# Decoder layer with latent attention, mixed self/cross attention and routed experts

A Trainium2 kernel in raw Bass, and a series of changes to it. Each change is traced through the code, then its result is given.

The kernel runs a decoder layer in stages: latent attention, projections for a second attention over self and context keys, that attention in `mixed_attention`, then routing and experts. `mixed_attention` makes 32 steps, one per batch and group of four heads, with K = 2 buffer sets; while the tensor engine makes the scores and values of step `it`, it also makes a list of small jobs for the next step's row maxima and for the output sums. Each job takes one of three `pM` slots, each one PSUM bank; the tensor engine raises `job_done`, and the vector engine reads the slot and raises `job_read`. The maxima are collected in `negm`, transposed by the "turn" jobs, copied to `mT`, and sent by the sync queue's `row` into row 96 of `qs` or `qc`, so that the score product subtracts them. Explicit semaphores order the engines, with the job thresholds computed from `first_job`, `turned` and `before`.

## The inputs

The reference program's inputs, by name, type and shape:

~~~text
x: float32 [8, 512, 256]
ctx_512: float32 [8, 1601, 128]
L0_attn_Wq: float32 [256, 16, 64]
L0_attn_Wkv_down: float32 [256, 64]
L0_attn_Wk_up: float32 [64, 16, 64]
L0_attn_Wv_up: float32 [64, 16, 64]
L0_attn_Wout: float32 [16, 64, 256]
L0_xattn_Wk: float32 [256, 256]
L0_xattn_bk: float32 [256]
L0_xattn_Wq: float32 [256, 256]
L0_xattn_bq: float32 [256]
L0_xattn_Wv: float32 [256, 256]
L0_xattn_bv: float32 [256]
L0_xattn_Wck: float32 [128, 256]
L0_xattn_bck: float32 [256]
L0_xattn_Wcq: float32 [256, 256]
L0_xattn_bcq: float32 [256]
L0_xattn_Wcv: float32 [128, 256]
L0_xattn_bcv: float32 [256]
L0_xattn_Wp: float32 [256, 256]
L0_xattn_bp: float32 [256]
L0_ffn_router_w: float32 [8, 256]
L0_ffn_router_b: float32 [8]
L0_ffn_experts_inter: float32 [7, 256, 1024]
L0_ffn_experts_out: float32 [7, 1024, 256]
~~~

## The kernel

This version passes the check below. Parts that the changes do not touch are left out, as marked.

~~~python
from contextlib import ExitStack
import concourse.bass as bass
from concourse import mybir
F32 = mybir.dt.float32
F32R = mybir.dt.float32r
BF16 = mybir.dt.bfloat16
I32 = mybir.dt.int32
U32 = mybir.dt.uint32
ALU = mybir.AluOpType
ACT = mybir.ActivationFunctionType
AX = mybir.AxisListType
P = 128
B, S, D = 8, 512, 256
DC = D // P
TT = S // P
H0, HD, LD = 16, 64, 64
PAIRS = H0 // 2
H1, HW = 16, 16
QUADS = H1 // 4
SC, CW = 1601, 128
SCP = SC + 1
CT = -(-SC // P)
LAST = SC - (CT - 1) * P
CH = TT + CT
NE, NX, FI = 8, 7, 1024
FC = FI // P
CAP = (B * S) // NE
SLOTS = NX * CAP
ROW = D + 4
FAR = 65536
WEIGHT_SLOTS = 2
MASKED = -1e30
EPS = 1e-5
RSQRT_SEED = 0x5F3759DF
KCOLS = [(0, 400), (400, 400), (800, 400), (1200, 402)]
class Resources:
    def __init__(self, nc, ctx):
        self.nc, self.ctx = nc, ctx
    def sb(self, name, shape, dt):
        return self.ctx.enter_context(self.nc.sbuf_tensor(name, shape, dt))
    def ps(self, name, shape, dt=F32):
        return self.ctx.enter_context(self.nc.psum_tensor(name, shape, dt))
    def sem(self, name):
        return self.ctx.enter_context(self.nc.semaphore(name))
class Chain:
    def __init__(self, engine, sem, first, passed=None):
        self.engine, self.sem, self.first, self.n, self.passed = engine, sem, first, 0, passed
    def link(self, ins, apart=False):
        self.n += 1
        ins.then_inc(self.sem, 1)
        self.engine.wait_ge(self.sem, self.first + self.n)
        if apart:
            self.engine.sem_inc(self.passed, 1)
def at_least(engine, sem, value):
    if not isinstance(value, int) or value > 0:
        engine.wait_ge(sem, value)
def wait_apart(engine, passed, sem, value):
    engine.wait_ge(sem, value)
    engine.sem_inc(passed, 1)
def batches(engine, body):
    body(0)
    with engine.Fori(1, B) as b:
        body(b)
def slotted_steps(engine, count, slots, body):
    for n in range(slots):
        body(n, n, slots)
    with engine.Fori(1, count // slots - 1) as m:
        for k in range(slots):
            body(m * slots + k, k, slots)
    for k in range(slots):
        body(count - slots + k, k, slots - 1 - k)
LN_LINKS = 14
# ... lines 73 to 96 left out
def ln_work(r, tag):
    return {"stats": r.sb(f"stats_{tag}", [P, TT, 6], F32), "mv": r.sb(f"mv_{tag}", [P, TT, 2], F32),
            "var": r.sb(f"var_{tag}", [P, TT], F32), "rstd": r.sb(f"rstd_{tag}", [P, TT], F32),
            "newton": r.sb(f"newton_{tag}", [P, TT], F32)}
def transpose_tokens(nc, xn, ident, pT):
    for d in range(DC):
        for t in range(TT):
            last = nc.tensor.transpose(pT[:, d, t * P:(t + 1) * P], xn[:, t, d * P:(d + 1) * P], ident[:, :])
    return last
# ... lines 106 to 234 left out
def latent_stage(nc, g, i):
    with ExitStack() as ctx:
# ... lines 237 to 239 left out
        K = 2
# ... lines 241 to 256 left out
        JOBS = PAIRS + 1
        HALF = PAIRS // 2
        @block.sync
        def _(sp):
            def load_x(b):
                sp.dma_start(x[:, :, :], i["x"][b].rearrange("(t p) d -> p t d", p=P)).then_inc(x_in, 16)
# ... lines 263 to 287 left out
            def norm(b):
                chain = Chain(dve, chain_s, b * LN_LINKS, passed)
                dve.wait_ge(x_in, b * 16 + 16)
                at_least(dve, tr_done, b)
                layer_norm(nc, chain, x, xn, w).then_inc(xn_ready, 1)
# ... lines 293 to 308 left out
        def _(act):
            def turned(b, k):
                act.wait_ge(tr_done, b + 1)
                for d in range(DC):
                    nc.scalar.activation(xnT[k][:, d, :], pT[:, d, :], ACT.Copy).then_inc(xnT_ready, 1)
# ... lines 314 to 327 left out
        def _(pe):
            def turn(b):
                pe.wait_ge(xn_ready, b + 1)
                at_least(pe, xnT_ready, b * DC)
                transpose_tokens(nc, xn, g["ident"], pT).then_inc(tr_done, 1)
# ... lines 333 to 354 left out
def latent_attention(nc, g):
    with ExitStack() as ctx:
        r = Resources(nc, ctx)
        K = 4
        q1 = [r.sb(f"b_q1_{k}", [P, 2, S], F32R) for k in range(K)]
        R = 96
# ... lines 361 to 378 left out
        STEPS = B * PAIRS
        MJ = 2 * TT + 1
        LOADS = 6
        PIECES = 4
        def is_first(it):
            return isinstance(it, int) and it == 0
        def steps(engine, body):
            slotted_steps(engine, STEPS, K, body)
        @block.sync
        def _(sp):
            def load(it, k):
# ... lines 390 to 393 left out
                sp.dma_start(v[k][:, :, :], g["lat_v"][it // PAIRS]).then_inc(loaded[k], 16)
            def row(it, k):
                sp.wait_ge(mT_ready, it + 1)
                sp.dma_start(q2[k][R:R + 1, :, :].bitcast(F32), mT[k][:, :].bitcast(F32)).then_inc(row_in[k], 16)
# ... lines 398 to 401 left out
            def body(it, k, follow):
                if follow >= 3:
                    at_least(sp, pv_done, it * TT)
                    load(it + 3, (k + 3) % K)
                if follow >= 2:
                    row(it + 2, (k + 2) % K)
# ... lines 408 to 410 left out
            def body(it, k, follow):
                pool.wait_ge(rec_done, PIECES * it + PIECES)
                at_least(pool, stored[k], (it // K) * 16)
                nc.gpsimd.tensor_tensor(z[k][:, :], y[k % 2][:, 0, :], rec[k % 2][:, :], ALU.mult).then_inc(z_ready, 1)
                pool.wait_ge(z_ready, it + 1)
                pool.dma_start(g["z0"][it], z[k][:, :]).then_inc(stored[k], 16)
# ... lines 417 to 420 left out
        def _(dve):
# ... lines 422 to 424 left out
            last.then_inc(ones_set, 1)
            def read_max(it, k, j):
                slot = (k * MJ + j) % 2
                dve.wait_ge(max_mm, it * MJ + j + 1)
                if j < 2 * TT:
                    nc.vector.tensor_reduce(negm[k][:, j:j + 1], pM[:, slot, 0:P * (j % TT + 1)], AX.X, ALU.max,
                                            negate=True).then_inc(max_red, 1)
                else:
                    nc.vector.tensor_copy(mT[k][:, :], pM[0:2 * TT, slot, 0:P]).then_inc(mT_ready, 1)
            def reciprocals(it, k, piece):
                if piece == 0:
                    dve.wait_ge(y_ready, it + 1)
                part = slice(piece * S // PIECES, (piece + 1) * S // PIECES)
                nc.vector.reciprocal(rec[k % 2][:, part], y[k % 2][:, 1, part]).then_inc(rec_done, 1)
# ... lines 439 to 441 left out
            def body(it, k, follow):
                for j in range(MJ):
                    if follow >= 2:
                        read_max(it + 2, (k + 2) % K, j)
                    if not is_first(it) and j >= MJ - PIECES:
                        reciprocals(it - 1, k - 1, j - (MJ - PIECES))
# ... lines 448 to 452 left out
            def copy_sums(it, k):
                act.wait_ge(pv_done, it * TT + TT)
                at_least(act, z_ready, it - 1)
                nc.scalar.activation(y[k % 2][:, :, :], pY[:, :, :], ACT.Copy).then_inc(y_ready, 1)
            def body(it, k, follow):
                for j in range(TT):
                    act.wait_ge(st_done, it * TT + j + 1)
                    nc.scalar.activation(prob[:, j, :, P * j:S], pS[:, j % 2, :, P * j:S], ACT.Exp, scale=HD ** -0.5).then_inc(exp_done, 1)
                    if j == 1 and not is_first(it):
                        copy_sums(it - 1, k - 1)
# ... lines 463 to 465 left out
        def _(pe):
            def max_job(it, k, j):
# ... lines 468 to 470 left out
                if not (isinstance(it, int) and it == 0 and j < 2):
                    if j >= 2:
                        pe.wait_ge(max_red, it * (MJ - 1) + j - 1)
                    elif j == 1:
                        pe.wait_ge(mT_ready, it)
                    else:
                        pe.wait_ge(max_red, it * (MJ - 1))
                if j < 2 * TT:
                    h, t = j // TT, j % TT
                    nc.tensor.matmul(pM[:, slot, 0:P * (t + 1)], q1[k][:, h, t * P:(t + 1) * P], k1[k][:, 0:P * (t + 1)],
                                     start=True, stop=False)
                    nc.tensor.matmul(pM[:, slot, P * t:P * (t + 1)], g["identb"][:, :], g["mask_n"][:, :],
                                     start=False, stop=True).then_inc(max_mm, 1)
                else:
                    pe.wait_ge(max_red, it * (MJ - 1) + MJ - 1)
                    nc.tensor.transpose(pM[0:2 * TT, slot, 0:P], negm[k][:, :], g["ident"][:, :]).then_inc(max_mm, 1)
            for n in range(2):
                for j in range(MJ):
# ... lines 489 to 512 left out
            def body(it, k, follow):
                made = 0
                def some(n):
                    nonlocal made
                    for j in range(made, min(made + n, MJ if follow >= 2 else 0)):
                        max_job(it + 2, (k + 2) % K, j)
                    made += n
                for j in range(TT):
                    scores(it, k, j, some)
                    if j >= 2:
                        values(it, k, j - 2)
                    elif not is_first(it):
                        values(it - 1, k - 1, j + 2)
                    if j == 1:
                        some(1)
# ... lines 528 to 530 left out
def cross_stage(nc, g, i):
    with ExitStack() as ctx:
# ... lines 533 to 555 left out
        jobs += [("key", m, n) for m in range(DC) for n in range(4)]
        jobs += [("cval", n) for n in range(-(-CT // 2))]
        jobs += [("split", t, m) for t in range(3) for m in range(DC)]
        jobs += [("val", n) for n in range(TT // 2)]
        NJ = len(jobs)
        kinds = {"ctx": ("ctx",), "split": ("key", "split"), "value": ("cval", "val")}
        def count(kind, upto):
            return sum(1 for q in jobs[:upto] if q[0] in kinds[kind])
        NCTX, NSPL, NVAL = (count(n, NJ) for n in ("ctx", "split", "value"))
        NCOL = [(0, 400), (400, 400), (800, 400), (1200, 401)]
        NKEY, NCV = sum(q[0] == "key" for q in jobs), sum(q[0] == "cval" for q in jobs)
        def freed(engine, b, n):
            kind = jobs[n][0]
            if kind == "ctx":
                engine.wait_ge(ctr, b * NCTX + count("ctx", n + 1))
            elif kind in ("key", "split"):
                engine.wait_ge(low, b * NSPL + count("split", n + 1))
            else:
                engine.wait_ge(vals, b * NVAL + count("value", n + 1))
        @block.sync
        def _(sp):
            def load_context(b):
                sp.dma_start(c[:, 0:CT - 1, :], i["ctx"][b, 0:(CT - 1) * P].rearrange("(t p) d -> p t d", p=P)).then_inc(c_in, 16)
                sp.dma_start(c[0:LAST, CT - 1, :], i["ctx"][b, (CT - 1) * P:SC]).then_inc(c_in, 16)
            def load_z(b):
                sp.dma_start(z[:, :, :], g["z0"][bass.ds(b * PAIRS, PAIRS)].rearrange("q p n -> p q n")).then_inc(z_in, 16)
            def load_x(b):
                sp.dma_start(x[:, :, :], i["x"][b].rearrange("(t p) d -> p t d", p=P)).then_inc(x_in, 16)
# ... lines 584 to 614 left out
            with sp.Fori(0, B - 1) as b:
                batch(b, True)
            batch(B - 1, False)
            sp.wait_ge(keys_out, B * 64)
            sp.wait_ge(cvals_out, B * 32 * QUADS)
# ... lines 620 to 623 left out
        def _(pool):
            nc.gpsimd.memset(vx[:, :, :, HW:2 * HW], 1.0).then_inc(ones_set, 1)
        @block.scalar
        def _(act):
            def batch(b):
                for n, job in enumerate(jobs):
                    if job[0] == "ctx":
                        if n == 0:
                            at_least(act, job_done, b * NJ)
                        at_least(act, job_done, b * NJ + n + 1)
                        lo, hi = job[1] * 512, min(SC, job[1] * 512 + 512)
                        nc.scalar.activation(cT[:, lo:hi], pJ[:, n % 4, 0:hi - lo], ACT.Copy).then_inc(ctr, 1)
                    if job == ("split", 0, 0):
# ... lines 637 to 639 left out
                    if job[0] in ("key", "split"):
# ... lines 641 to 645 left out
                        if job[0] == "key":
                            lo, wd = NCOL[job[2]]
                            dst, src, bias = ch[:, job[1], lo:lo + wd], pJ[:, n % 4, 0:wd], g["bias_col"][:, 3, job[1]:job[1] + 1]
                        else:
                            dst, src, bias = sh[:, job[1], job[2], :], pJ[:, n % 4, :], g["bias_col"][:, job[1], job[2]:job[2] + 1]
                        nc.scalar.activation(dst, src, ACT.Identity, bias=bias).then_inc(high, 1)
            batches(act, batch)
        @block.vector
        def _(dve):
            dve.wait_ge(ones_set, 1)
            def batch(b):
                chain = Chain(dve, chain_s, b * (LN_LINKS + 1), passed)
                def norm():
# ... lines 659 to 666 left out
                    layer_norm(nc, chain, x, xn, w).then_inc(xn_ready, 1)
                for n, job in enumerate(jobs):
                    if n == 4:
                        norm()
                    if job[0] in ("key", "split"):
                        at_least(dve, high, b * NSPL + count("split", n + 1))
                        if job[0] == "key":
                            lo, wd = NCOL[job[2]]
                            dst, hi_, src, bias = (cl[:, job[1], lo:lo + wd], ch[:, job[1], lo:lo + wd], pJ[:, n % 4, 0:wd],
                                                   g["bias_col"][:, 3, job[1]:job[1] + 1])
                        else:
                            dst, hi_, src, bias = (sl[:, job[1], job[2], :], sh[:, job[1], job[2], :], pJ[:, n % 4, :],
                                                   g["bias_col"][:, job[1], job[2]:job[2] + 1])
                        nc.vector.scalar_tensor_tensor(out=dst, in0=src, scalar=bias, in1=hi_.bitcast(F32),
                                                       op0=ALU.add, op1=ALU.subtract).then_inc(low, 1)
                    if job[0] in ("cval", "val"):
                        if job[1] == 0:
                            done, each = (cvals_out, 32) if job[0] == "cval" else (vals_out, 16)
                            at_least(dve, done, b * each * QUADS)
                        at_least(dve, job_done, b * NJ + n + 1)
                        for a in range(2):
                            tile = 2 * job[1] + a
                            if job[0] == "cval" and tile >= CT:
                                continue
                            rows = LAST if job[0] == "cval" and tile == CT - 1 else P
                            at, row = (tile + TT, 1) if job[0] == "cval" else (tile, 0)
                            last = nc.vector.tensor_tensor(
                                vx[0:rows, at, :, 0:HW], pJ[0:rows, n % 4, a * D:(a + 1) * D].rearrange("p (h n) -> p h n", h=H1),
                                g["bias_row"][0:rows, row, :].rearrange("p (h n) -> p h n", h=H1), ALU.add)
                        last.then_inc(vals, 1)
            batches(dve, batch)
        @block.tensor
        def _(pe):
            def batch(b):
                for n, job in enumerate(jobs):
                    if n >= 4:
                        freed(pe, b, n - 4)
                    if n == 0:
                        at_least(pe, c_in, b * 32 + 32)
                        at_least(pe, low, b * NSPL)
                        at_least(pe, vals, b * NVAL)
                    slot = pJ[:, n % 4, :]
                    if job[0] == "ctx":
                        for q in range(4):
                            t = job[1] * 4 + q
                            if t < CT:
                                rows = P if t < CT - 1 else LAST
                                last = nc.tensor.transpose(slot[:, q * P:q * P + rows], c[0:rows, t, :], g["ident"][0:rows, 0:rows])
                        last.then_inc(job_done, 1)
                    if n == 3:
# ... lines 717 to 723 left out
                    if job[0] == "key":
                        at_least(pe, ctr, b * NCTX + NCTX)
                        lo, wd = NCOL[job[2]]
                        nc.tensor.matmul(slot[:, 0:wd], g["xWck"][:, job[1] * P:(job[1] + 1) * P], cT[:, lo:lo + wd],
                                         start=True, stop=True).then_inc(job_done, 1)
                    if job[0] == "cval":
                        for a in range(2):
                            t = 2 * job[1] + a
                            if t < CT:
                                rows = P if t < CT - 1 else LAST
                                last = nc.tensor.matmul(slot[0:rows, a * D:(a + 1) * D], cT[:, t * P:t * P + rows], g["xWcv"][:, :],
                                                        start=True, stop=True)
                        last.then_inc(job_done, 1)
# ... lines 737 to 741 left out
                    if job[0] == "split":
                        wt = g[("xWq", "xWk", "xWcq")[job[1]]]
                        for d in range(DC):
                            last = nc.tensor.matmul(slot, wt[:, d, job[2] * P:(job[2] + 1) * P], xnT[:, d, :],
                                                    start=d == 0, stop=d == DC - 1)
                        last.then_inc(job_done, 1)
                    if job[0] == "val":
                        for a in range(2):
                            t = 2 * job[1] + a
                            for d in range(DC):
                                last = nc.tensor.matmul(slot[:, a * D:(a + 1) * D], xnT[:, d, t * P:(t + 1) * P], g["xWv"][:, d, :],
                                                        start=d == 0, stop=d == DC - 1)
                        last.then_inc(job_done, 1)
            batches(pe, batch)
def mixed_attention(nc, g):
    with ExitStack() as ctx:
        r = Resources(nc, ctx)
        K = 2
        R = 96
# ... lines 761 to 765 left out
        part = [r.sb(f"d_part_{k}", [P, 4 * TT, 4], F32) for k in range(K)]
        negm = [r.sb(f"d_negm_{k}", [P, 8 * TT], F32) for k in range(K)]
        mT = [r.sb(f"d_mT_{k}", [4 * TT, 2, P], F32R) for k in range(K)]
        z = [r.sb(f"d_z_{k}", [P, TT * 4, HW], F32) for k in range(K)]
        prob = r.sb("d_prob", [P, 2, 4, S], F32)
        y = r.sb("d_y", [P, 2, S], F32)
        rec = r.sb("d_rec", [P, 2, TT * 4], F32)
        mean = r.sb("d_mean", [P, TT * 4, HW], F32)
        RING = 3
        pM = r.ps("d_pM", [P, RING, S])
        pS = r.ps("d_pS", [P, 2, 2, S])
        pY = r.ps("d_pY", [P, S])
        in_self, in_cross, in_v, self_row, cross_row, stored = (
            [r.sem(f"d_{n}_{k}") for k in range(K)] for n in ("in_self", "in_cross", "in_v", "self_row", "cross_row", "stored"))
        job_done, job_read, comb = (r.sem(n) for n in ("d_job_done", "d_job_read", "d_comb"))
        self_set, cross_set = ([r.sem(f"d_{n}_{k}") for k in range(K)] for n in ("self_set", "cross_set"))
        st_done, exp_done, pv_done, y_ready, rec_done, mean_done, z_part = (r.sem(n) for n in (
            "d_st_done", "d_exp_done", "d_pv_done", "d_y_ready", "d_rec_done", "d_mean_done", "d_z_part"))
        block = ctx.enter_context(nc.Block())
        STEPS = B * QUADS
        SELF, NK = 4 * TT, len(KCOLS)
        MAXIMA = ([("self", n) for n in range(SELF)] + [("turn", 0)]
                  + [("cross", n) for n in range(SELF * NK)] + [("turn", 1)])
        MJ = len(MAXIMA)
        EARLY, LATE = 8, 44
        def is_first(it, n=0):
            return isinstance(it, int) and it == n
        def step_jobs(first, last):
            jobs = list(MAXIMA) if not last else []
            if not first:
                jobs.insert(min(EARLY, len(jobs)), ("sums", 1))
            jobs.insert(min(LATE, len(jobs)), ("sums", 0))
            return jobs
        def first_job(it):
            return MJ if is_first(it) else MJ - 1 + (MJ + 2) * it
        def turned(it, which):
            return first_job(it) + step_jobs(is_first(it), False).index(("turn", which)) + 1
        def before(it, n):
            if n >= RING:
                return RING
            jobs_before = MJ if is_first(it) else MJ + 1 if is_first(it, 1) else MJ + 2
            return n + jobs_before - max(m for m in range(jobs_before) if m % RING == n)
        def steps(engine, body):
            slotted_steps(engine, STEPS, K, body)
        @block.sync
        def _(sp):
            def stack(dst, parts, it, sem):
                for row, src in enumerate(parts):
                    sp.dma_start(dst[row * HW:(row + 1) * HW, :, :].bitcast(F32), src[it].rearrange("(h d) n -> d h n", h=4)).then_inc(sem, 16)
            def load_self(it, k):
                stack(qs[k], [g["s1h"][0], g["s1h"][0], g["s1l"][0], g["s1l"][0]], it, in_self[k])
                stack(ks[k], [g["s1h"][1], g["s1l"][1], g["s1h"][1], g["s1l"][1]], it, in_self[k])
            def load_cross(it, k):
                stack(qc[k], [g["s1h"][2], g["s1h"][2], g["s1l"][2], g["s1l"][2]], it, in_cross[k])
                stack(kc[k], [g["c1h"], g["c1l"], g["c1h"], g["c1l"]], it, in_cross[k])
            def load_v(it, k):
                sp.dma_start(v[k][:, 0:CH - 1, :], g["v1"][it][:, 0:CH - 1]).then_inc(in_v[k], 16)
                sp.dma_start(v[k][0:LAST, CH - 1, :], g["v1"][it][0:LAST, CH - 1]).then_inc(in_v[k], 16)
            def row(k, which):
                q, done = ((qs, self_row), (qc, cross_row))[which]
                sp.dma_start(q[k][R:R + 1, :, :].bitcast(F32), mT[k][:, which, :].bitcast(F32)).then_inc(done[k], 16)
            for n in range(K):
                load_self(n, n)
                load_cross(n, n)
                load_v(n, n)
            sp.wait_ge(job_read, MJ)
            row(0, 0)
            row(0, 1)
            def body(it, k, follow):
                if follow >= 2:
                    sp.wait_ge(st_done, it * 2 * CH + 2 * TT)
                    load_self(it + 2, k)
                if follow >= 1:
                    sp.wait_ge(job_read, turned(it, 0))
                    row(1 - k, 0)
                    sp.wait_ge(job_read, turned(it, 1))
                    row(1 - k, 1)
                if follow >= 2:
                    sp.wait_ge(st_done, it * 2 * CH + 2 * CH)
                    load_cross(it + 2, k)
                    sp.wait_ge(pv_done, it * CH + CH)
                    load_v(it + 2, k)
            steps(sp, body)
        def fill(engine, stack, k, value, done):
            engine.memset(stack[k][4 * HW:R + int(value), :, :].bitcast(F32), value).then_inc(done[k], 1)
        @block.gpsimd
        def _(pool):
            fill(nc.gpsimd, kc, 0, 1.0, cross_set)
            fill(nc.gpsimd, qs, 1, 0.0, self_set)
            fill(nc.gpsimd, ks, 1, 1.0, self_set)
            fill(nc.gpsimd, qc, 1, 0.0, cross_set)
            fill(nc.gpsimd, kc, 1, 1.0, cross_set)
            def body(it, k, follow):
                pool.wait_ge(z_part, 2 * it + 2)
                pool.dma_start(g["z1"][it], z[k][:, :, :].rearrange("p a b -> p (a b)")).then_inc(stored[k], 16)
            steps(pool, body)
            for k in range(K):
                pool.wait_ge(stored[k], 16 * STEPS // K)
        @block.vector
        def _(dve):
            fill(nc.vector, qs, 0, 0.0, self_set)
            fill(nc.vector, ks, 0, 1.0, self_set)
            fill(nc.vector, qc, 0, 0.0, cross_set)
            def read_max(k, kind, n, number, slot):
                dve.wait_ge(job_done, number + 1)
                if kind == "self":
                    nc.vector.tensor_reduce(negm[k][:, n:n + 1], pM[:, slot, 0:P * (n % TT + 1)], AX.X, ALU.max,
                                            negate=True).then_inc(job_read, 1)
                elif kind == "cross":
                    nc.vector.tensor_reduce(part[k][:, n // NK, n % NK:n % NK + 1], pM[:, slot, 0:KCOLS[n % NK][1]], AX.X,
                                            ALU.max, negate=True).then_inc(job_read, 1)
                    if n == SELF * NK - 1:
                        dve.wait_ge(job_read, number + 1)
                        nc.vector.tensor_reduce(negm[k][:, SELF:2 * SELF], part[k][:, :, :], AX.X, ALU.min).then_inc(comb, 1)
                else:
                    nc.vector.tensor_copy(mT[k][:, n, :], pM[0:SELF, slot, 0:P]).then_inc(job_read, 1)
            def read_sums(it, k, cross, number, slot):
                sums = pM[:, slot, :].rearrange("p (a b) -> p a b", b=2 * HW)
                dve.wait_ge(job_done, number + 1)
                nc.vector.reciprocal(rec[:, cross, :], sums[:, :, HW]).then_inc(rec_done, 1)
                dve.wait_ge(rec_done, 2 * it + cross + 1)
                factor = rec[:, cross, :].unsqueeze(2).broadcast_to([P, TT * 4, HW])
                if not cross:
                    at_least(dve, stored[k], it // K * 16)
                    nc.vector.tensor_tensor(z[k][:, :, :], sums[:, :, 0:HW], factor, ALU.mult).then_inc(job_read, 1)
                    dve.wait_ge(job_read, number + 1)
                    dve.sem_inc(z_part, 1)
                else:
                    nc.vector.tensor_tensor(mean[:, :, :], sums[:, :, 0:HW], factor, ALU.mult).then_inc(job_read, 1)
                    dve.wait_ge(job_read, number + 1)
                    nc.vector.tensor_tensor(z[k][:, :, :], z[k][:, :, :], mean[:, :, :], ALU.add).then_inc(z_part, 1)
            for number, (kind, n) in enumerate(MAXIMA):
                read_max(0, kind, n, number, number % RING)
            def body(it, k, follow):
                for n, (kind, m) in enumerate(step_jobs(is_first(it), follow == 0)):
                    number, slot = first_job(it) + n, n % RING
                    if kind != "sums":
                        read_max(1 - k, kind, m, number, slot)
                    else:
                        read_sums(it - m, 1 - k if m else k, m, number, slot)
            steps(dve, body)
            n = len(step_jobs(False, True))
            read_sums(STEPS - 1, (STEPS - 1) % K, 1, first_job(STEPS - 1) + n, n % RING)
        def chunk(c):
            if c < TT:
                return 0, c, c * P, P
            return 1, c - TT, 0, P if c < CH - 1 else LAST
        @block.scalar
        def _(act):
            def copy_sums(it, cross):
                act.wait_ge(pv_done, it * CH + (CH if cross else TT))
                at_least(act, z_part, 2 * it - 1 + cross)
                nc.scalar.activation(y[:, cross, :], pY[:, :], ACT.Copy).then_inc(y_ready, 1)
            def body(it, k, follow):
                for c in range(CH):
                    _, _, lo, n = chunk(c)
                    for a in range(2):
                        act.wait_ge(st_done, (it * CH + c) * 2 + a + 1)
                        nc.scalar.activation(prob[0:n, (k * CH + c) % 2, 2 * a:2 * a + 2, lo:S], pS[0:n, a, :, lo:S], ACT.Exp,
                                             scale=HW ** -0.5).then_inc(exp_done, 1)
                    if c == 0 and not is_first(it):
                        copy_sums(it - 1, 1)
                    if c == TT:
                        copy_sums(it, 0)
# ... lines 930 to 932 left out
        def _(pe):
            def slot_read(it, n, number):
                at_least(pe, job_read, number - before(it, n) + 1)
            def make_max(it, k, kind, n, number, slot):
                if kind == "self":
                    if n == 0:
                        pe.wait_ge(self_set[k], 2)
                        pe.wait_ge(in_self[k], (it // K) * 128 + 128)
                    h, t = n // TT, n % TT
                    nc.tensor.matmul(pM[:, slot, 0:P * (t + 1)], qs[k][0:R, h, t * P:(t + 1) * P], ks[k][0:R, h, 0:P * (t + 1)],
                                     start=True, stop=False)
                    nc.tensor.matmul(pM[:, slot, P * t:P * (t + 1)], g["identb"][:, :], g["mask_n"][:, :],
                                     start=False, stop=True).then_inc(job_done, 1)
                elif kind == "cross":
                    if n == 0:
                        pe.wait_ge(cross_set[k], 2)
                        pe.wait_ge(in_cross[k], (it // K) * 128 + 128)
                    (lo, w), h, t = KCOLS[n % NK], n // NK // TT, n // NK % TT
                    nc.tensor.matmul(pM[:, slot, 0:w], qc[k][0:R, h, t * P:(t + 1) * P], kc[k][0:R, h, lo:lo + w],
                                     start=True, stop=True).then_inc(job_done, 1)
                elif n == 0:
                    pe.wait_ge(job_read, number)
                    nc.tensor.transpose(pM[0:SELF, slot, 0:P], negm[k][:, 0:SELF], g["ident"][:, :]).then_inc(job_done, 1)
                else:
                    pe.wait_ge(comb, it + 1)
                    nc.tensor.transpose(pM[0:SELF, slot, 0:P], negm[k][:, SELF:2 * SELF], g["ident"][:, :]).then_inc(job_done, 1)
            def make_sums(it, cross, slot):
                pe.wait_ge(y_ready, 2 * it + cross + 1)
                for t in range(TT):
                    last = nc.tensor.transpose(pM[:, slot, t * P:(t + 1) * P], y[:, cross, t * P:(t + 1) * P], g["ident"][:, :])
                last.then_inc(job_done, 1)
            for n, (kind, m) in enumerate(MAXIMA):
                if n >= RING:
                    pe.wait_ge(job_read, n - RING + 1)
                make_max(0, 0, kind, m, n, n % RING)
            def values(it, k, c):
                cross, j, lo, n = chunk(c)
                if c == 0:
                    pe.wait_ge(in_v[k], (it // K) * 32 + 32)
                if j == 0:
                    at_least(pe, y_ready, 2 * it + cross)
                pe.wait_ge(exp_done, (it * CH + c) * 2 + 2)
                for h in range(4):
                    last = nc.tensor.matmul(pY[32 * h:32 * h + 32, lo:S], v[k][0:n, c, 32 * h:32 * h + 32],
                                            prob[0:n, (k * CH + c) % 2, h, lo:S], start=j == 0, stop=c in (TT - 1, CH - 1))
                last.then_inc(pv_done, 1)
            def body(it, k, follow):
                jobs = step_jobs(is_first(it), follow == 0)
                shares, made = 5 * CH - 3, 0
                def jobs_upto(share):
                    nonlocal made
                    upto = min(len(jobs), -(-len(jobs) * share // shares)) if follow else (share >= shares // 2) + (share > 8)
                    for n in range(made, min(upto, len(jobs))):
                        kind, m = jobs[n]
                        number = first_job(it) + n
                        slot_read(it, n, number)
                        if kind != "sums":
                            make_max(it + 1, 1 - k, kind, m, number, n % RING)
                        else:
                            make_sums(it - m, m, n % RING)
                    made = max(made, upto)
                share = 0
                for c in range(CH):
                    cross, j, lo, n = chunk(c)
                    keys, qry = (kc, qc) if cross else (ks, qs)
                    if j == 0:
                        pe.wait_ge((cross_row if cross else self_row)[k], (it // K) * 16 + 16)
                    for h in range(4):
                        a = h // 2
                        if h % 2 == 0 and c > 0:
                            pe.wait_ge(exp_done, (it * CH + c) * 2 + a - 1)
                        last = nc.tensor.matmul(pS[0:n, a, h % 2, lo:S], keys[k][:, h, j * P:j * P + n], qry[k][:, h, lo:S],
                                                start=True, stop=bool(cross))
                        if not cross:
                            last = nc.tensor.matmul(pS[:, a, h % 2, lo:lo + P], g["identb"][:, :], g["mask_t"][:, :],
                                                    start=False, stop=True)
                        if h % 2 == 1:
                            last.then_inc(st_done, 1)
                        share += 1
                        jobs_upto(share)
                    if c:
                        values(it, k, c - 1)
                    share += 1
                    jobs_upto(share)
                values(it, k, CH - 1)
                assert made >= len(jobs)
            steps(pe, body)
            n = len(step_jobs(False, True))
            slot_read(STEPS - 1, n, first_job(STEPS - 1) + n)
            make_sums(STEPS - 1, 1, n % RING)
def route_stage(nc, g, i):
    with ExitStack() as ctx:
        r = Resources(nc, ctx)
        K = 2
# ... lines 1027 to 1033 left out
        def small(name, dt=F32, shape=(P, TT, NE)):
            return r.sb(f"e_{name}", list(shape), dt)
        lg, wt, rest, eq, s1, s2, gt, both, where, pick = (small(n) for n in (
            "lg", "wt", "rest", "eq", "s1", "s2", "gt", "both", "where", "pick"))
# ... lines 1038 to 1052 left out
        FRONT_LINKS, BACK_LINKS = LN_LINKS + 1, 36
        def over_tiles(a):
            return a.unsqueeze(2).broadcast_to([P, TT, NE])
        @block.sync
        def _(sp):
            def load(b, k):
                for q in range(QUADS):
                    sp.dma_start(z[k][:, :, q * 4 * HW:(q + 1) * 4 * HW],
                                 g["z1"][b * QUADS + q].rearrange("p (t n) -> p t n", t=TT)).then_inc(z_in, 16)
# ... lines 1062 to 1076 left out
            def copy_z(b):
                act.wait_ge(zt_done, b + 1)
                at_least(act, o_done, b)
                for d in range(DC):
                    nc.scalar.activation(zT[:, d, :], pT[:, d, :], ACT.Copy).then_inc(zT_ready, 1)
# ... lines 1082 to 1092 left out
        def _(dve):
            V = nc.vector
# ... lines 1095 to 1108 left out
            def batch(b, k, follow):
# ... lines 1110 to 1138 left out
                for t in range(TT):
                    ins = V.tensor_tensor(run[:, t + 1, :], run[:, t, :], mask[:, t, :], ALU.add)
                    if t == TT - 1:
                        ins.then_inc(mask_ready, 1)
                        dve.wait_ge(mask_ready, b + 1)
                    else:
                        link(ins)
                dve.wait_ge(pos_done, b + 1)
# ... lines 1147 to 1170 left out
        def _(pe):
# ... lines 1172 to 1197 left out
            def positions(b):
                pe.wait_ge(mask_ready, b + 1)
                for t in range(TT):
                    nc.tensor.matmul(pC[:, t, :], g["before"][:, :], mask[:, t, :], start=True, stop=False)
                    last = nc.tensor.matmul(pC[:, t, :], g["onesb"][:, :], run[:, t, :], start=False, stop=True)
                last.then_inc(pos_done, 1)
            turn_z(0, 0)
# ... lines 1205 to 1216 left out
        def _(pool):
            def batch(b, k, follow):
# ... lines 1219 to 1222 left out
                for n in range(2):
                    for t in range(TT):
                        pool.indirect_dma_start(
                            out=g["slot_rows"], out_offset=bass.IndirectOffsetOnAxis(ap=idx[k][:, n, t:t + 1].bitcast(U32), axis=0),
                            in_=rows[k][:, n, t, :], in_offset=None, bounds_check=SLOTS - 1, oob_is_err=False).then_inc(sent, 16)
            slotted_steps(pool, B, K, batch)
            pool.wait_ge(sent, B * 16 * 2 * TT)
def load_weights(sp, g, i, e, k):
    sp.dma_start(g["wi"][k][:, :, :], i["wi"][e].rearrange("(c p) f -> p c f", p=P)).then_inc(g["weights_in"][k], 16)
    sp.dma_start(g["wo"][k][:, :, :], i["wo"][e].rearrange("(c p) d -> p c d", p=P)).then_inc(g["weights_in"][k], 16)
def expert_stage(nc, g, i):
    with ExitStack() as ctx:
        r = Resources(nc, ctx)
        K = WEIGHT_SLOTS
        CTT = CAP // P
# ... lines 1238 to 1259 left out
            def load_rows(e, k):
                sp.dma_start(rows[k][:, :, :], g["slot_rows"][bass.ds(e * CAP, CAP)].rearrange("(t p) c -> p t c", p=P)).then_inc(rows_in[k], 16)
            def body(e, k):
                sp.wait_ge(o_done, e - K + 1)
                load_weights(sp, g, i, e, k)
                sp.wait_ge(added, (e - K + 1) * 16 * CTT)
                load_rows(e, k)
# ... lines 1267 to 1275 left out
            def body(e, k):
                pe.wait_ge(rows_in[k], (e // K) * 16 + 16)
                at_least(pe, xT_ready, e * DC)
                for d in range(DC):
                    for t in range(CTT):
                        last = nc.tensor.transpose(pT[:, d, t * P:(t + 1) * P], rows[k][:, t, d * P:(d + 1) * P], g["ident"][:, :])
                last.then_inc(tr_done, 1)
                pe.wait_ge(xT_ready, e * DC + DC)
                pe.wait_ge(weights_in[k], (e // K) * 32 + 32)
                for f in range(FC):
                    if f >= 4:
                        pe.wait_ge(h_ready, e * FC + f - 3)
                    for d in range(DC):
                        last = nc.tensor.matmul(pH[:, f % 4, :], wi[k][:, d, f * P:(f + 1) * P], xT[:, d, :],
                                                start=d == 0, stop=d == DC - 1)
                    last.then_inc(h_done, 1)
                pe.wait_ge(h_ready, e * FC + FC)
                at_least(pe, y_ready, e)
                for t in range(CTT):
                    for f in range(FC):
                        last = nc.tensor.matmul(pO[:, t, :], hT[:, f, t * P:(t + 1) * P], wo[k][:, f, :],
                                                start=f == 0, stop=f == FC - 1)
                last.then_inc(o_done, 1)
# ... lines 1299 to 1301 left out
            def body(e, k):
                act.wait_ge(tr_done, e + 1)
                at_least(act, h_done, e * FC)
                for d in range(DC):
                    nc.scalar.activation(xT[:, d, :], pT[:, d, :], ACT.Copy).then_inc(xT_ready, 1)
                at_least(act, o_done, e)
                for f in range(FC):
                    act.wait_ge(h_done, e * FC + f + 1)
                    nc.scalar.activation(hT[:, f, :], pH[:, f % 4, :], ACT.Relu).then_inc(h_ready, 1)
# ... lines 1311 to 1313 left out
            def body(e, k):
                dve.wait_ge(o_done, e + 1)
                at_least(dve, added, e * 16 * CTT)
                for t in range(CTT):
                    last = nc.vector.tensor_scalar(y[k][:, t, :], pO[:, t, :], rows[k][:, t, D:D + 1], None, ALU.mult)
                last.then_inc(y_ready, 1)
# ... lines 1320 to 1322 left out
            def body(e, k):
                pool.wait_ge(y_ready, e + 1)
                at_least(pool, added, e * 16 * CTT)
                pool.sem_inc(passed, 1)
                for t in range(CTT):
                    pool.indirect_dma_start(
                        out=i["out"].rearrange("b s d -> (b s) d"), out_offset=bass.IndirectOffsetOnAxis(ap=rows[k][:, t, D + 1:D + 2].bitcast(U32), axis=0),
                        in_=y[k][:, t, :], in_offset=None, bounds_check=B * S - 1, oob_is_err=False,
                        compute_op=ALU.add).then_inc(added, 16)
            experts(pool, body)
def decoder_layer(nc, i):
    with ExitStack() as ctx:
        r = Resources(nc, ctx)
        def dram(name, shape, dt):
            return nc.dram_tensor(name, shape, dt, kind="Internal").ap()
# ... lines 1338 to 1378 left out
INPUTS = {"x": "x", "ctx_512": "ctx", "L0_attn_Wq": "Wq", "L0_attn_Wkv_down": "Wkv_down", "L0_attn_Wk_up": "Wk_up",
# ... lines 1380 to 1384 left out
def kernel(**inputs):
# ... lines 1386 to 1390 left out
    for name, short in INPUTS.items():
        a = np.ascontiguousarray(inputs[name])
        arrays[f"in_{name}"] = a
        aps[short] = nc.dram_tensor(f"in_{name}", a.shape, mybir.dt.from_np(a.dtype), kind="ExternalInput").ap()
    aps["out"] = nc.dram_tensor("out", [B, S, D], F32, kind="ExternalOutput").ap()
# ... lines 1396 to 1399 left out
~~~

## The check

Each version is built for the chip and then run in the instruction-level simulator with its race detector on. The run must end, and the outputs must be finite and agree with the reference within bounds. A version can fail by a data race (a PSUM bank conflict among them), a semaphore race, a deadlock, NaN or inf, wrong values, a read of memory that it has not written, or a refusal by the build. The simulator fills memory that was never written with NaN and refuses most reads of bytes that still belong to an earlier tile.

## Change 1, to the kernel above

~~~diff
--- before.py
+++ after.py
@@ -784,26 +784,27 @@
         block = ctx.enter_context(nc.Block())
         STEPS = B * QUADS
         SELF, NK = 4 * TT, len(KCOLS)
-        MAXIMA = ([("self", n) for n in range(SELF)] + [("turn", 0)]
-                  + [("cross", n) for n in range(SELF * NK)] + [("turn", 1)])
+        CROSS = [("cross", n) for n in range(SELF * NK)]
+        MAXIMA = [("self", n) for n in range(SELF)] + CROSS[:4] + [("turn", 0)] + CROSS[4:]
         MJ = len(MAXIMA)
-        EARLY, LATE = 8, 44
+        TURN, EARLY, LATE = 3, 9, 45
         def is_first(it, n=0):
             return isinstance(it, int) and it == n
         def step_jobs(first, last):
             jobs = list(MAXIMA) if not last else []
+            jobs.insert(min(TURN, len(jobs)), ("turn", 1))
             if not first:
                 jobs.insert(min(EARLY, len(jobs)), ("sums", 1))
             jobs.insert(min(LATE, len(jobs)), ("sums", 0))
             return jobs
         def first_job(it):
-            return MJ if is_first(it) else MJ - 1 + (MJ + 2) * it
-        def turned(it, which):
-            return first_job(it) + step_jobs(is_first(it), False).index(("turn", which)) + 1
+            return MJ if is_first(it) else MJ - 1 + (MJ + 3) * it
+        def turned(it, which, last=False):
+            return first_job(it) + step_jobs(is_first(it), last).index(("turn", which)) + 1
         def before(it, n):
             if n >= RING:
                 return RING
-            jobs_before = MJ if is_first(it) else MJ + 1 if is_first(it, 1) else MJ + 2
+            jobs_before = MJ if is_first(it) else MJ + 2 if is_first(it, 1) else MJ + 3
             return n + jobs_before - max(m for m in range(jobs_before) if m % RING == n)
         def steps(engine, body):
             slotted_steps(engine, STEPS, K, body)
@@ -828,18 +829,17 @@
                 load_self(n, n)
                 load_cross(n, n)
                 load_v(n, n)
-            sp.wait_ge(job_read, MJ)
+            sp.wait_ge(job_read, MAXIMA.index(("turn", 0)) + 1)
             row(0, 0)
-            row(0, 1)
             def body(it, k, follow):
+                sp.wait_ge(job_read, turned(it, 1, follow == 0))
+                row(k, 1)
                 if follow >= 2:
                     sp.wait_ge(st_done, it * 2 * CH + 2 * TT)
                     load_self(it + 2, k)
                 if follow >= 1:
                     sp.wait_ge(job_read, turned(it, 0))
                     row(1 - k, 0)
-                    sp.wait_ge(job_read, turned(it, 1))
-                    row(1 - k, 1)
                 if follow >= 2:
                     sp.wait_ge(st_done, it * 2 * CH + 2 * CH)
                     load_cross(it + 2, k)
@@ -900,7 +900,7 @@
                 for n, (kind, m) in enumerate(step_jobs(is_first(it), follow == 0)):
                     number, slot = first_job(it) + n, n % RING
                     if kind != "sums":
-                        read_max(1 - k, kind, m, number, slot)
+                        read_max(k if (kind, m) == ("turn", 1) else 1 - k, kind, m, number, slot)
                     else:
                         read_sums(it - m, 1 - k if m else k, m, number, slot)
             steps(dve, body)
@@ -951,7 +951,7 @@
                     nc.tensor.matmul(pM[:, slot, 0:w], qc[k][0:R, h, t * P:(t + 1) * P], kc[k][0:R, h, lo:lo + w],
                                      start=True, stop=True).then_inc(job_done, 1)
                 elif n == 0:
-                    pe.wait_ge(job_read, number)
+                    pe.wait_ge(job_read, number - (MAXIMA.index(("turn", 0)) - SELF))
                     nc.tensor.transpose(pM[0:SELF, slot, 0:P], negm[k][:, 0:SELF], g["ident"][:, :]).then_inc(job_done, 1)
                 else:
                     pe.wait_ge(comb, it + 1)
@@ -981,12 +981,14 @@
                 shares, made = 5 * CH - 3, 0
                 def jobs_upto(share):
                     nonlocal made
-                    upto = min(len(jobs), -(-len(jobs) * share // shares)) if follow else (share >= shares // 2) + (share > 8)
+                    upto = min(len(jobs), -(-len(jobs) * share // shares)) if follow else (share > 2) + (share > 8) + (share >= shares // 2)
                     for n in range(made, min(upto, len(jobs))):
                         kind, m = jobs[n]
                         number = first_job(it) + n
                         slot_read(it, n, number)
-                        if kind != "sums":
+                        if (kind, m) == ("turn", 1):
+                            make_max(it, k, kind, m, number, n % RING)
+                        elif kind != "sums":
                             make_max(it + 1, 1 - k, kind, m, number, n % RING)
                         else:
                             make_sums(it - m, m, n % RING)
~~~

The change moves the cross-maxima transpose and `row(k, 1)` into the step that uses them, and issues four cross jobs before ("turn", 0). Two things are to be checked: whether `first_job`, `turned` and `before` match the jobs that `step_jobs` yields, last step included, and whether the sync queue's wait before `row(k, 1)` follows the `mT[k]` copy without closing a circle of waits.

`MAXIMA` has 81 entries, so the prologue makes jobs 0 to 80 and `first_job(0)` is 81. Step 0 has 83 jobs and a middle step 84; `MJ - 1 + (MJ + 3) * it` gives 164 for step 1 and 84 more per step, and `before` uses 81, 83 and 84. The last list is turn 1, sums 1, sums 0: `turned(31, 1, True)` finds index 0, the jobs go out at shares 3, 9 and 41, and the closing sums are index 3. The ("turn", 0) wait of `number` - 4 still covers self column 15, five places ahead.

Elsewhere ("turn", 1) is index 3, made at share 3 of chunk 0. It needs `comb` at `it + 1`, raised after the preceding list's last cross job. Its copy fills `mT[k][:, 1, :]` and brings `job_read` to `turned(it, 1)`, so `row(k, 1)` follows the data. Of the row DMAs, chunk 0 needs only `self_row[k]`, sent earlier; `cross_row[k]` is first awaited at chunk 4. The sync queue's preceding `pv_done` wait concerns step `it - 1` alone, so no circle closes.

Verdict: it passes the check.

Result: the version passed the check.

## Change 2, on top of change 1

~~~diff
--- before.py
+++ after.py
@@ -951,7 +951,7 @@
                     nc.tensor.matmul(pM[:, slot, 0:w], qc[k][0:R, h, t * P:(t + 1) * P], kc[k][0:R, h, lo:lo + w],
                                      start=True, stop=True).then_inc(job_done, 1)
                 elif n == 0:
-                    pe.wait_ge(job_read, number - (MAXIMA.index(("turn", 0)) - SELF))
+                    pe.wait_ge(job_read, number)
                     nc.tensor.transpose(pM[0:SELF, slot, 0:P], negm[k][:, 0:SELF], g["ident"][:, :]).then_inc(job_done, 1)
                 else:
                     pe.wait_ge(comb, it + 1)
~~~

The change makes the tensor engine wait, before the ("turn", 0) transpose, for `job_read` to reach `number` rather than a value four lower. Two things are to be checked: whether the vector engine can read the four cross jobs ahead of the transpose without needing anything the tensor engine issues later, and whether the wait covers all sixteen self columns of `negm[k]` in the prologue and in the steps.

Ahead of ("turn", 0) the tensor engine has issued every earlier job of the list, and the slot wait, in the prologue as in `slot_read`, has already reached `job_read` at `number` - 2. The new wait adds the reads of the last two cross jobs. For cross jobs 0 to 3, `read_max` waits only for `job_done` at its own number plus one and reduces into `part`; the `comb` branch is taken at n = 63 alone. Besides the self jobs, which wait on `job_done` alone, the other jobs ahead in a step are ("turn", 1) at index 3, a copy that waits on `job_done`, and ("sums", 1) at index 9, whose further waits, `rec_done` and `job_read`, are met by the vector engine's own instructions. None of them needs the transpose, so the count is reached.

In the prologue `number` is 20, which is 16 self reads and 4 cross reads. In step 0 the transpose is index 21 and self job 15 is index 16; later they are 22 and 17. Each self read's increment sits on its `tensor_reduce`, so at `number` all sixteen columns of `negm[k][:, 0:SELF]` are written before the transpose reads them.

Verdict: it passes the check.

Result: the version passed the check.

## Change 3, on top of change 1

~~~diff
--- before.py
+++ after.py
@@ -804,7 +804,7 @@
         def before(it, n):
             if n >= RING:
                 return RING
-            jobs_before = MJ if is_first(it) else MJ + 2 if is_first(it, 1) else MJ + 3
+            jobs_before = MJ if is_first(it) else MJ + 1 if is_first(it, 1) else MJ + 2
             return n + jobs_before - max(m for m in range(jobs_before) if m % RING == n)
         def steps(engine, body):
             slotted_steps(engine, STEPS, K, body)
~~~

The change lowers by one the job counts that `before` uses for the step ahead, to `MJ + 1` for step 1 and `MJ + 2` for later steps. Two things are to be checked: whether the `job_read` waits up to job 1 of step 1 and job 2 of later steps cover their `pM` slots' last readers, and whether every such wait is reachable without later tensor work.

Step 0 has 83 jobs, so step 1 starts at number 164. With 82, `before` gives 1, 4 and 4 for jobs 0, 1 and 2. Job 0 therefore waits for `job_read` at 164 - 1 + 1 = 164, which means all earlier jobs are read. Job 1's own wait, 162, is below the 164 that its slot needs, but the tensor queue has already passed 164. In later steps let f be `first_job(it)`. With 83, `before` gives 2, 2 and 5, so the waits are f - 1, f and f - 2. The last readers of the slots, jobs 81, 82 and 83 of the step ahead, need f - 2, f - 1 and f. Job 1's wait for f stands ahead of job 2's write, so all three are covered.

The count f needs only reads of jobs already issued. The vector engine waits there for those jobs' `job_done`, for its own `rec_done` and `job_read`, and for `stored[k]` before ("sums", 0). That store is of the output two steps earlier, released by ("sums", 1), which was read one step earlier. No later tensor instruction is needed.

Verdict: it passes the check.

Result: the version passed the check.

## Change 4, to the kernel above

~~~diff
--- before.py
+++ after.py
@@ -797,9 +797,9 @@
             jobs.insert(min(LATE, len(jobs)), ("sums", 0))
             return jobs
         def first_job(it):
-            return MJ if is_first(it) else MJ - 1 + (MJ + 2) * it
-        def turned(it, which):
-            return first_job(it) + step_jobs(is_first(it), False).index(("turn", which)) + 1
+            return MJ if is_first(it) else MJ - 1 + (MJ + 3) * it
+        def turned(it, which, last=False):
+            return first_job(it) + step_jobs(is_first(it), last).index(("turn", which)) + 1
         def before(it, n):
             if n >= RING:
                 return RING
~~~

The change makes `first_job` advance by `MJ + 3` jobs per step in place of `MJ + 2`, and gives `turned` an optional `last` argument. Two things are to be checked: whether `first_job(it)` equals the number of jobs issued before step `it`, and whether the thresholds on `job_done` and `job_read` derived from it are reached by the increments that the engines make.

The prologue makes `MJ` = 82 jobs. Step 0's list is the 82 maxima plus ("sums", 0), 83 jobs, so 165 jobs precede step 1. `first_job(1)` is now 81 + 85 = 166, one too many. `first_job(0)` is 82 still, so step 0 runs correctly to `job_done` = `job_read` = 165. The new `last` argument defaults to False and alters no call.

In step 1, chunk 0, share 1 gives `upto` = 2, so the tensor engine is to make jobs 0 and 1 after the first head's score product. Job 0 has number 166 and `before(1, 0)` = 2, so it waits for `job_read` at 165, passes, and raises `job_done` to 166. The vector engine's `dve.wait_ge(job_done, number + 1)` for job 0 asks for 167. Job 1, number 167, waits for `job_read` at 167 - 2 + 1 = 166.

`job_read` stays at 165 until the vector engine reads job 0, and `job_done` stays at 166 until the tensor engine makes job 1. Each waits for the other, and `st_done` for chunk 0 of step 1 never comes.

Verdict: it deadlocks.

Result: the version deadlocked.

~~~text
DeadlockException: Deadlock detected!
simulate(): machine quiescent with 63 timeline(s) still parked — deadlock:
  core 0 I-4617: parked on SemWait { wait: SyncWait { sync_type: semaphore, id: 197, ant_name: Some("d_st_done"), wait_mode: sem_ge_imm, wait_value: Some(42), wait_reg: None }, receive_overhead_ns: 0 }
  core 0 I-4802: parked on SemWait { wait: SyncWait { sync_type: semaphore, id: 203, ant_name: Some("d_z_part"), wait_mode: sem_ge_imm, wait_value: Some(2), wait_reg: None }, receive_overhead_ns: 8 }
  core 0 I-5186: parked on SemWait { wait: SyncWait { sync_type: semaphore, id: 190, ant_name: Some("d_job_done"), wait_mode: sem_ge_imm, wait_value: Some(167), wait_reg: None }, receive_overhead_ns: 7 }
[cut]
~~~
